# A change to a kernel

A Trainium2 kernel in Tile for eight cores. Each change is traced through the code before it is run; then its result is given, and at the end why.

## The inputs

From the reference program:

~~~python
kernel_name = 'mk_audio_tower_d1_tok_audfeat512_r4_a30714'
~~~

The reference program's inputs, by name, type and shape, before any split over the cores:

~~~text
x: bfloat16 [64, 375, 128]
L0_tok_W: bfloat16 [128, 2048]
L0_tok_b: bfloat16 [128]
L0_attn_w_qkv: bfloat16 [128, 384]
L0_attn_w_out: bfloat16 [128, 128]
L0_attn_b_out: bfloat16 [128]
L0_ffn_w1: bfloat16 [64, 128, 256]
L0_ffn_b1: bfloat16 [64, 256]
L0_ffn_w2: bfloat16 [64, 256, 128]
L0_ffn_b2: bfloat16 [64, 128]
L0_ffn_router_w: bfloat16 [128, 64]
L0_ffn_router_b: bfloat16 [64]
~~~

## The kernel

This version passes the check below.

~~~python
import numpy as np
import ml_dtypes
from concourse import mybir
BF = mybir.dt.bfloat16
F32 = mybir.dt.float32
AF = mybir.ActivationFunctionType
OP = mybir.AluOpType
AX = mybir.AxisListType
NP = 4
NT = 46
TOK = 368
E = 64
H = 256
D = 128
def input_shard_spec():
    return {"x": (("core_a", "core_b", "hbm"), None, None)}
def _consts():
    bf = ml_dtypes.bfloat16
    ident = np.eye(128, dtype=np.float32)
    kmask = np.zeros((128, 8, NT), np.float32)
    for h in range(8):
        kmask[16 * h:16 * h + 16, h, :] = 0.25
    vmask = np.zeros((128, 34), np.float32)
    vmask[0:46, 0:16] = 1.0
    vmask[46:92, 16:32] = 1.0
    vmask[0:46, 32] = 1.0
    vmask[46:92, 33] = 1.0
    allc = np.concatenate([ident, kmask.reshape(128, -1), vmask], axis=1)
    return allc.astype(bf)
def kernel(tc, ins, outs):
    nc = tc.nc
    x, out = ins["x"], outs[0]
    ctab = nc.inline_tensor(_consts(), name="ctab")
    NC_ = 128 + 8 * NT + 34
    NPB = 4
    ET = mybir.EngineType
    GT = 184
    CE = 16
    dcomb = [nc.dram_tensor(f"dcomb{g}", [E, GT], BF) for g in range(2)]
    with tc.sbuf_pool(name="big", bufs=1) as big, tc.sbuf_pool(name="wk", bufs=2) as wk, \
            tc.manual_schedule(engines={ET.PE, ET.Activation, ET.DVE, ET.Pool}):
        cst = big.tile([128, NC_], BF, name="cst")
        ident = cst[:, 0:128]
        kmask = cst[:, 128:128 + 8 * NT]
        vmask = cst[:, 128 + 8 * NT:NC_]
        X = big.tile([96, NP, 8, 128], BF, name="X")
        xT = [big.tile([128, 1032], BF, name=f"xT{j}") for j in range(NP)]
        xTv = [t[:, 0:1024].rearrange("d (r s m) -> d r s m", r=8, s=2) for t in xT]
        xf = x[:, :, :].flatten().rearrange("(r d) -> r d", d=128)
        Wsb = big.tile([128, 2048], BF, name="Wsb")
        wqkv = big.tile([128, 384], BF, name="wqkv")
        wout = big.tile([128, 128], BF, name="wout")
        brow = big.tile([1, 2, 128], BF, name="brow")
        rw = big.tile([128, E], BF, name="rw")
        rbrow = big.tile([1, E], BF, name="rbrow")
        rlast = big.tile([1, E], BF, name="rlast")
        b2sb = big.tile([E, D], BF, name="b2sb")
        w1 = big.tile([128, E, H], BF, name="w1")
        w2 = big.tile([128, E, 2, D], BF, name="w2")
        w1d, w2d, b1d = ins["L0_ffn_w1"], ins["L0_ffn_w2"], ins["L0_ffn_b1"]
        def xrows(b, n):
            return xf[375 * b:375 * b + n, :].rearrange("(m r) d -> m (r d)", r=8)
        def load_x1(s, j):
            nc.sync.dma_start(out=X[48 * s:48 * s + 48, j].rearrange("m r d -> m (r d)"), in_=xrows(2 * j + s, 384))
        wz = big.tile([128, 512], BF, name="wz")
        nc.vector.memset(wz[:], 0.0)
        nc.vector.memset(X[64:96, 3, :, :], 0.0)
        nc.scalar.dma_start(out=cst[:, 0:128], in_=ctab[:, 0:128])
        nc.scalar.dma_start(out=Wsb[:, 0:1024], in_=ins["L0_tok_W"][:, 0:1024])
        nc.scalar.dma_start(out=Wsb[:, 1024:2048], in_=ins["L0_tok_W"][:, 1024:2048])
        nc.scalar.dma_start(out=cst[:, 128:NC_], in_=ctab[:, 128:NC_])
        for j in range(3):
            load_x1(0, j)
            load_x1(1, j)
        load_x1(0, 3)
        nc.sync.dma_start(out=X[48:80, 3].rearrange("m r d -> m (r d)"), in_=xrows(7, 256))
        nc.sync.dma_start(out=X[80:94, 3].rearrange("m r d -> m (r d)"),
                          in_=xf[2625 + 256:2625 + 368, :].rearrange("(m r) d -> m (r d)", r=8))
        nc.sync.dma_start(out=X[94:95, 3, 0:7].rearrange("m r d -> m (r d)"),
                          in_=xf[2625 + 368:3000, :].rearrange("(m r) d -> m (r d)", r=7))
        nc.gpsimd.dma_start(out=brow[:, 0], in_=ins["L0_tok_b"][:].unsqueeze(0))
        nc.gpsimd.dma_start(out=brow[:, 1], in_=ins["L0_attn_b_out"][:].unsqueeze(0))
        nc.gpsimd.dma_start(out=rlast[:], in_=ins["L0_ffn_router_w"][127:128, :])
        nc.gpsimd.dma_start(out=rbrow[:], in_=ins["L0_ffn_router_b"][:].unsqueeze(0))
        nc.gpsimd.dma_start(out=wqkv[:], in_=ins["L0_attn_w_qkv"][:, :])
        nc.gpsimd.dma_start(out=rw[:], in_=ins["L0_ffn_router_w"][:, :])
        nc.gpsimd.dma_start(out=wout[:], in_=ins["L0_attn_w_out"][:, :])
        nc.gpsimd.dma_start(out=b2sb[:], in_=ins["L0_ffn_b2"][:, :])
        lrow = []
        for k in range(NPB):
            lr = wk.tile([1, 8, H], BF, name="lr", tag="cb", bufs=6)
            nc.sync.dma_start(out=lr[:], in_=ins["L0_ffn_w1"][8 * k:8 * k + 8, 127:128, :].rearrange("e d h -> d e h"))
            lrow.append(lr)
        nc.sync.dma_start(out=w1[127:128, :, :], in_=b1d[:, :].unsqueeze(0))
        lbs = {}
        NS = 4
        def load_w1r(k, eng):
            sl = slice(8 * k, 8 * k + 8)
            eng.dma_start(out=w1[0:112, sl], in_=w1d[sl, 0:112, :].rearrange("e d h -> d e h"))
            eng.dma_start(out=w1[112:127, sl], in_=w1d[sl, 112:127, :].rearrange("e d h -> d e h"))
        def load_lb(k, eng):
            lbs[k] = wk.tile([128, 8, H], BF, name="lb", bufs=4)
            eng.dma_start(out=lbs[k][:], in_=w1d[8 * k:8 * k + 8, 127:128, :].rearrange("e d h -> d e h").to_broadcast([128, 8, H]))
        def load_w1(k, eng):
            load_w1r(k, eng)
            if k >= NPB:
                load_lb(k, eng)
        def load_w2(k, eng):
            sl = slice(8 * k, 8 * k + 8)
            eng.dma_start(out=w2[:, sl], in_=w2d[sl].rearrange("e (p c) d -> p e c d", c=2))
        for k in range(NPB):
            lbs[k] = wk.tile([128, 8, H], BF, name="lb", bufs=4)
        for k in range(NS):
            load_w1(k, nc.sync)
            load_w2(k, nc.sync)
        nc.scalar.preload_act_table_set("natural_log_exp_and_others")
        ones = big.tile([1, 128], BF, name="ones")
        nc.vector.memset(ones[:], 1.0)
        x2 = [big.tile([128, 2, 128], BF, name=f"x2_{g}") for g in range(2)]
        eps = big.tile([128, 1], F32, name="eps")
        nc.vector.memset(eps[:], 1e-5)
        mhalf = big.tile([128, 2], F32, name="mhalf")
        nc.vector.memset(mhalf[:], -0.5)
        for j in range(NP):
            nc.vector.memset(xT[j][:, 0:1024].rearrange("d (a m) -> d a m", m=64)[:, :, 48:64], 0.0)
            nc.vector.memset(xT[j][:, 1024:1032], 0.0)
        for g in range(2):
            nc.vector.memset(x2[g][:, :, 127:128], 1.0)
        Vbd = [big.tile([92, 2, 2, 4, 34], BF, name=f"Vbd{g}") for g in range(2)]
        rwp = big.tile([128, E], BF, name="rwp")
        x2T = [big.tile([128, 2, 2, NT], BF, name=f"x2T{g}") for g in range(2)]
        hb = [big.tile([128, 2, 128], BF, name=f"hb{g}") for g in range(2)]
        WT = big.tile([128, 16, 128], BF, name="WT")
        combT = [big.tile([E, 2, 2 * NT], BF, name=f"combT{g}") for g in range(2)]
        ysb = [big.tile([128, GT], BF, name=f"ysb{g}") for g in range(2)]
        osb = [big.tile([92, 2 * D], BF, name=f"osb{g}") for g in range(2)]
        every = [big.tile([92, 8, 2 * D], BF, name=f"every{g}") for g in range(2)]
        nsub = [0]
        def w1_sub(n=1):
            for _ in range(n):
                i = nsub[0]
                if i >= 16:
                    return
                sl = slice(4 * i, 4 * i + 4)
                eng = nc.vector if i >= 12 else nc.gpsimd
                eng.tensor_tensor(w1[0:127, sl], w1[0:127, sl], lbs[i // 2][0:127, 4 * (i % 2):4 * (i % 2) + 4],
                                  op=OP.subtract)
                nsub[0] += 1
        with tc.psum_pool(name="ph", bufs=1) as ph:
            hpt = [ph.tile([128, 512], F32, name=f"hps{g}") for g in range(2)]
            hps = [hpt[j // 2][:, 128 * (j % 2):128 * (j % 2) + 128] for j in range(NP)]
            y = hpt[0][:].rearrange("p (g t) -> p g t", g=2)[:, :, 0:GT]
            T = [dict(), dict()]
            wt = [None]
            def warm(n, w=128):
                for _ in range(n):
                    nc.tensor.matmul(wt[0][:, 0:w], wz[:, 0:128], wz[:, 0:w], start=True, stop=True,
                                     skip_group_check=True)
            pools = [None, None]
            def ptile(g, shape, dt=F32):
                return pools[g].tile(shape, dt, name="p", tag="p")
            def stats(g, nm):
                mv = wk.tile([128, 2, 2], F32, name=nm + "v", bufs=2)
                st = wk.tile([128, 2, 6], F32, name=nm + "s", bufs=2)
                for a in range(2):
                    nc.vector.bn_stats(st[:, a], hps[2 * g + a])
                for a in range(2):
                    nc.vector.bn_aggr(mv[:, a], st[:, a])
                T[g]["mv"] = mv
            def rstd(g, nm):
                r1 = wk.tile([128, 2], F32, name=nm + "m", bufs=2)
                nc.scalar.activation(r1[:], T[g]["mv"][:, :, 1], AF.Ln, bias=eps[:])
                r2 = wk.tile([128, 2], F32, name=nm + "e", bufs=2)
                nc.scalar.activation(r2[:], r1[:], AF.Exp, scale=-0.5)
                T[g]["rs"] = r2
            def rstd_pool(g, nm):
                r1 = wk.tile([128, 2], F32, name=nm + "m", bufs=2)
                nc.gpsimd.tensor_scalar(r1[:], T[g]["mv"][:, :, 1], 1e-5, None, op0=OP.add)
                r2 = wk.tile([128, 2], F32, name=nm + "e", bufs=2)
                nc.gpsimd.tensor_tensor(r2[:], r1[:], mhalf[:], op=OP.pow)
                T[g]["rs"] = r2
            def xpose_w(i):
                pt = ptile(0, [128, 4, 128], BF)
                Wv = Wsb[:].rearrange("e (d p) -> e p d", p=16)
                for q in range(4):
                    nc.tensor.transpose(pt[:, q], Wv[:, 4 * i + q, :], ident[:, :])
                if i % 2 == 1:
                    nc.scalar.copy(WT[:, 4 * i:4 * i + 4], pt[:])
                else:
                    nc.vector.tensor_copy(WT[:, 4 * i:4 * i + 4], pt[:])
            def warm_p(n):
                t = ptile(1, [128, 512])
                for _ in range(n):
                    nc.tensor.matmul(t[:, 0:128], wz[:, 0:128], wz[:, 0:128], start=True, stop=True)
            def s_x(j):
                g = j // 2
                pt = ptile(g, [128, 8, 96], BF)
                for r in range(8):
                    nc.tensor.transpose(pt[:, r], X[:, j, r, :], ident[0:96, 0:96])
                pv = pt[:].rearrange("d r (s m) -> d r s m", s=2)
                if j == 0:
                    nc.vector.tensor_copy(xTv[j][:, :, :, 0:48], pv)
                else:
                    nc.scalar.copy(xTv[j][:, :, :, 0:48], pv)
                nc.vector.memset(xTv[j][:, 7, :, 46:47], 0.0)
            def s_patch(j):
                if True:
                    nc.tensor.matmul(hps[j], ones[:], brow[:, 0], start=(j % 2 == 0), stop=False, skip_group_check=True)
                    for p in range(16):
                        o = 128 * (p % 8) + p // 8
                        nc.tensor.matmul(hps[j], xT[j][:, o:o + 128], WT[:, p], start=False, stop=(p == 15),
                                         skip_group_check=True)
            def s_ln1(g):
                stats(g, "a")
            def s_rs1(g):
                rstd(g, "a")
            def s_nb(g):
                nb = wk.tile([128, 1], F32, name="nb", bufs=4)
                nc.vector.scalar_tensor_tensor(nb[:], T[g]["mv"][:, 1, 0:1], -1.0, T[g]["rs"][:, 1:2], op0=OP.mult, op1=OP.mult)
                T[g]["nb"] = nb
            def norm(g, out0, out1, w):
                s_nb(g)
                nc.vector.tensor_scalar(out0, hps[2 * g][:, 0:w], T[g]["mv"][:, 0, 0:1], T[g]["rs"][:, 0:1],
                                        op0=OP.subtract, op1=OP.mult)
                nc.scalar.activation(out1, hps[2 * g + 1][:, 0:w], AF.Identity, scale=T[g]["rs"][:, 1:2], bias=T[g]["nb"][:])
            def s_st(g, a):
                if a == 0:
                    T[g]["mv"] = wk.tile([128, 2, 2], F32, name="av", bufs=2)
                    T[g]["st"] = wk.tile([128, 2, 6], F32, name="as", bufs=2)
                nc.vector.bn_stats(T[g]["st"][:, a], hps[2 * g + a])
            def s_ag(g):
                for a in range(2):
                    nc.vector.bn_aggr(T[g]["mv"][:, a], T[g]["st"][:, a])
            def s_hn(g):
                hn = wk.tile([128, 2, 128], BF, name="hn", bufs=2)
                norm(g, hn[:, 0], hn[:, 1], 128)
                T[g]["hn"] = hn
            def s_hnT(g):
                pt = ptile(g, [128, 2, 128], BF)
                for a in range(2):
                    nc.tensor.transpose(pt[:, a], T[g]["hn"][:, a], ident[:, :])
                hnT = wk.tile([128, 4, 64], BF, name="hnT", bufs=2)
                nc.scalar.copy(hnT[:].rearrange("p s n -> p (s n)"), pt[:].rearrange("p a n -> p (a n)"))
                T[g]["hnT"] = hnT
            def s_qk(g):
                hf = T[g]["hnT"][:].rearrange("p s n -> p (s n)")
                pq = ptile(g, [128, 2, 256])
                nc.tensor.matmul(pq[:, 1], wqkv[:, 128:256], hf, start=True, stop=True)
                nc.tensor.matmul(pq[:, 0], wqkv[:, 0:128], hf, start=True, stop=True)
                kT = wk.tile([128, 4, 64], BF, name="kT", bufs=2)
                nc.scalar.copy(kT[:].rearrange("p s n -> p (s n)"), pq[:, 1])
                qT = wk.tile([128, 4, 64], BF, name="qT", bufs=2)
                nc.scalar.copy(qT[:].rearrange("p s n -> p (s n)"), pq[:, 0])
                T[g].update(kT=kT, qT=qT)
            def s_hnd(g):
                hnd = wk.tile([128, 4, 2, NT], BF, name="hnd", bufs=2)
                nc.vector.tensor_copy(hnd[:], T[g]["hnT"][:, :, 0:NT].unsqueeze(2).to_broadcast([128, 4, 2, NT]))
                T[g]["hnd"] = hnd
            def s_kbd(g, a):
                if a == 0:
                    T[g]["Kbd"] = [None, None]
                Kbd = wk.tile([128, 2, 8, NT], BF, name="Kbd", bufs=4)
                nc.vector.tensor_tensor(
                    Kbd[:],
                    T[g]["kT"][:, 2 * a:2 * a + 2, 0:NT].unsqueeze(2).to_broadcast([128, 2, 8, NT]),
                    kmask.rearrange("p (h k) -> p h k", h=8).unsqueeze(1).to_broadcast([128, 2, 8, NT]), op=OP.mult)
                T[g]["Kbd"][a] = Kbd
            def s_S(g, a):
                ps = ptile(g, [128, 8, NT])
                for s in range(2):
                    nc.tensor.matmul(ps[64 * s:64 * s + 64].rearrange("p h k -> p (h k)"),
                                     T[g]["qT"][:, 2 * a + s], T[g]["Kbd"][a][:, s].rearrange("p h k -> p (h k)"),
                                     start=True, stop=True)
                T[g]["ps", a] = ps
            def s_mx(g, a):
                mx = wk.tile([128, 8], F32, name="mx", bufs=4)
                nc.vector.tensor_reduce(mx[:], T[g]["ps", a][:], op=OP.max, axis=AX.X)
                T[g]["mx", a] = mx
            def s_sub(g, a):
                sx = wk.tile([128, 8, NT], F32, name="sx", bufs=4)
                nc.vector.tensor_tensor(sx[:], T[g]["ps", a][:], T[g]["mx", a][:].unsqueeze(2).to_broadcast([128, 8, NT]),
                                        op=OP.subtract)
                T[g]["sx", a] = sx
            def s_V(g):
                pv = ptile(g, [92, 4, 128])
                for s in range(4):
                    nc.tensor.matmul(pv[:, s], T[g]["hnd"][:, s].rearrange("p a n -> p (a n)"), wqkv[:, 256:384],
                                     start=True, stop=True, skip_group_check=True)
                T[g]["pv"] = pv
            def s_Vm(g):
                pv = T[g]["pv"]
                nc.vector.tensor_tensor(
                    Vbd[g][:, :, :, :, 0:32].rearrange("p a s g c -> p (a s g) c"),
                    pv[:].rearrange("p s (g c) -> p (s g) c", c=32),
                    vmask[0:92, 0:32].unsqueeze(1).to_broadcast([92, 16, 32]), op=OP.mult)
            def s_exp(g, a):
                P = wk.tile([128, 8 * NT], BF, name="P", bufs=4)
                nc.scalar.activation(P[:], T[g]["sx", a][:].rearrange("p h k -> p (h k)"), AF.Exp)
                T[g]["P", a] = P
            def s_PT(g, a, eng):
                if a == 0:
                    T[g]["PT"] = wk.tile([92, 2, 4, 128], BF, name="PT", bufs=2)
                pp = ptile(g, [92, 4, 128], BF)
                for q in range(4):
                    nc.tensor.transpose(pp[:, q], T[g]["P", a][:, 92 * q:92 * q + 92], ident[:, :])
                if eng == "a":
                    nc.scalar.copy(T[g]["PT"][:, a], pp[:])
                else:
                    nc.vector.tensor_copy(T[g]["PT"][:, a], pp[:])
            def s_PV(g):
                po = ptile(g, [128, 2, 4, 34])
                for a in range(2):
                    for s in range(2):
                        for q in range(4):
                            nc.tensor.matmul(po[64 * s:64 * s + 64, a, q], T[g]["PT"][:, a, q, 64 * s:64 * s + 64],
                                             Vbd[g][:, a, s, q], start=True, stop=True, skip_group_check=True)
                ri = wk.tile([128, 8, 2], F32, name="ri", bufs=2)
                pog = po[:].rearrange("p a q c -> p (a q) c")
                nc.vector.reciprocal(ri[:], pog[:, :, 32:34])
                on = wk.tile([128, 2, 128], BF, name="on", bufs=2)
                nc.vector.tensor_tensor(
                    on[:].rearrange("p a (q b c) -> p (a q) b c", q=4, b=2),
                    pog[:, :, 0:32].rearrange("p g (b c) -> p g b c", b=2),
                    ri[:].unsqueeze(3).to_broadcast([128, 8, 2, 16]), op=OP.mult)
                T[g]["on"] = on
            def s_oT(g):
                pt = ptile(g, [128, 2, 128], BF)
                for a in range(2):
                    nc.tensor.transpose(pt[:, a], T[g]["on"][:, a], ident[:, :])
                oT = wk.tile([128, 2, 128], BF, name="oT", bufs=2)
                nc.scalar.copy(oT[:], pt[:])
                T[g]["oT"] = oT
            def s_bo(g):
                for a in range(2):
                    nc.tensor.matmul(hps[2 * g + a], ones[:], brow[:, 1], start=False, stop=False, skip_group_check=True)
            def s_out(g):
                for a in range(2):
                    nc.tensor.matmul(hps[2 * g + a], T[g]["oT"][:, a], wout[:], start=False, stop=True,
                                     skip_group_check=True)
            def s_ln2(g):
                stats(g, "b")
            def s_rs2(g):
                rstd(g, "b")
            def s_x2(g):
                norm(g, x2[g][:, 0, 0:127], x2[g][:, 1, 0:127], 127)
            def s_x2T(g):
                pt = ptile(g, [128, 2, 2, 64], BF)
                for a in range(2):
                    nc.tensor.transpose(pt[:, a].rearrange("p s n -> p (s n)"), x2[g][:, a], ident[:, :])
                nc.vector.tensor_copy(x2T[g][:], pt[:, :, :, 0:NT])
                nc.scalar.copy(hb[g][:], hpt[g][:, 0:256].rearrange("p (a d) -> p a d", a=2))
            def s_logit(g):
                pl = ptile(g, [92, 2, E])
                for a in range(2):
                    nc.tensor.matmul(pl[:, a], x2T[g][:, a].rearrange("p s n -> p (s n)"), rwp[:], start=True, stop=True,
                                     skip_group_check=True)
                nm = wk.tile([92, 2], F32, name="nm", bufs=2)
                nc.vector.tensor_reduce(nm[:], pl[:], op=OP.max, axis=AX.X, negate=True)
                nl = wk.tile([92, 2, E], F32, name="nl", bufs=2)
                nc.vector.tensor_scalar(nl[:], pl[:], -1.0, None, op0=OP.mult)
                T[g].update(nl=nl, pl=pl, nm=nm)
            def s_e1(g):
                e1 = wk.tile([92, 2, E], F32, name="e1", bufs=2)
                sm = wk.tile([92, 2], F32, name="sm", bufs=2)
                for a in range(2):
                    nc.scalar.activation(e1[:, a], T[g]["pl"][:, a], AF.Exp, bias=T[g]["nm"][:, a:a + 1],
                                         accum_out=sm[:, a:a + 1])
                T[g].update(e1=e1, sm=sm)
            def s_th1(g):
                nh = wk.tile([92, 2], F32, name="nh", bufs=1)
                nc.vector.tensor_scalar(nh[:], T[g]["nm"][:], 0.5, None, op0=OP.mult)
                th = wk.tile([92, 2, E], F32, name="th", bufs=2)
                for a in range(2):
                    nc.scalar.activation(th[:, a], T[g]["pl"][:, a], AF.Tanh, bias=nh[:, a:a + 1], scale=0.5)
                T[g]["th"] = th
            def s_th2(g, nm):
                th = T[g]["th"]
                nc.vector.tensor_scalar(th[:], th[:], -1.0, 1.0, op0=OP.mult, op1=OP.add)
                re = wk.tile([92, 2, E], F32, name="re", bufs=2)
                nc.vector.reciprocal(re[:], th[:])
                ex = wk.tile([92, 2, E], F32, name=nm, bufs=2)
                nc.vector.tensor_scalar(ex[:], re[:], 2.0, -1.0, op0=OP.mult, op1=OP.add)
                T[g][nm] = ex
            def s_th3(g):
                sm = wk.tile([92, 2], F32, name="sm", bufs=2)
                nc.vector.tensor_reduce(sm[:], T[g]["e1"][:], op=OP.add, axis=AX.X)
                r1 = wk.tile([92, 2], F32, name="r1", bufs=2)
                nc.vector.reciprocal(r1[:], sm[:])
                nc.vector.tensor_scalar(r1[:], r1[:], 0.5, None, op0=OP.mult)
                r2 = wk.tile([92, 2], F32, name="r2", bufs=2)
                nc.vector.tensor_scalar(r2[:], r1[:], -1.0, None, op0=OP.mult)
                th = wk.tile([92, 2, E], F32, name="th", bufs=2)
                for a in range(2):
                    nc.scalar.activation(th[:, a], T[g]["e1"][:, a], AF.Tanh, scale=r1[:, a:a + 1], bias=r2[:, a:a + 1])
                T[g]["th"] = th
            def s_top(g, rnd):
                nl = T[g]["nl"]
                m8 = wk.tile([92, 2, 8], F32, name="m8", bufs=4)
                for a in range(2):
                    nc.vector.max(m8[:, a], nl[:, a])
                if rnd == 2:
                    nc.vector.memset(m8[:, :, 6:8], 3.0e38)
                for a in range(2):
                    nc.vector.match_replace(nl[:, a], m8[:, a], nl[:, a], -3.0e38)
            def s_top0(g):
                s_top(g, 0)
            def s_r(g):
                r1 = wk.tile([92, 2], F32, name="r1", bufs=2)
                nc.vector.reciprocal(r1[:], T[g]["sm"][:])
                r2 = wk.tile([92, 2], F32, name="r2", bufs=2)
                nc.vector.tensor_scalar(r2[:], r1[:], -1.0, None, op0=OP.mult)
                T[g].update(r1=r1, r2=r2)
            def s_z(g):
                r1, r2 = T[g]["r1"], T[g]["r2"]
                z = wk.tile([92, 2, E], F32, name="z", bufs=2)
                for a in range(2):
                    nc.scalar.activation(z[:, a], T[g]["e1"][:, a], AF.Exp, scale=r1[:, a:a + 1], bias=r2[:, a:a + 1])
                T[g]["z"] = z
            def s_top1(g):
                s_top(g, 1)
            def s_top2(g):
                s_top(g, 2)
            def s_comb(g):
                cw = wk.tile([92, 2, E], F32, name="cw", bufs=2)
                cs = wk.tile([92, 2], F32, name="cs", bufs=2)
                for a in range(2):
                    nc.vector.scalar_tensor_tensor(cw[:, a], T[g]["nl"][:, a], -1.0e38, T[g]["z"][:, a], op0=OP.is_gt,
                                                   op1=OP.mult, accum_out=cs[:, a:a + 1])
                rc = wk.tile([92, 2], F32, name="rc", bufs=2)
                nc.vector.reciprocal(rc[:], cs[:])
                cmb = wk.tile([92, 2, E], BF, name="cmb", bufs=2)
                nc.vector.tensor_tensor(cmb[:], cw[:], rc[:].unsqueeze(2).to_broadcast([92, 2, E]), op=OP.mult)
                T[g]["cmb"] = cmb
            def s_combT(g):
                pc = ptile(1, [E, 2, 92], BF)
                for a in range(2):
                    nc.tensor.transpose(pc[:, a], T[g]["cmb"][:, a], ident[0:92, 0:92])
                nc.vector.tensor_copy(combT[g][:], pc[:])
                nc.sync.dma_start(out=dcomb[g][:, :], in_=combT[g][:].rearrange("e a t -> e (a t)"))
            cbs = {}
            def s_cb(g, lo, hi):
                cb = wk.tile([128, CE, GT], BF, name="cb", tag="cb", bufs=6)
                nc.sync.dma_start(out=cb[:, 0:hi - lo], in_=dcomb[g][lo:hi, :].unsqueeze(0).to_broadcast([128, hi - lo, GT]))
                for e in range(lo, hi):
                    cbs[(g, e)] = (cb, e - lo)
            def s_y0(g):
                yg = y[:, g]
                nc.tensor.matmul(yg, b2sb[:], combT[g][:].rearrange("e a t -> e (a t)"), start=(g == 0), stop=False,
                                 skip_group_check=True)
                iv = ident.rearrange("p (s n) -> p s n", s=2)[:, :, 0:NT]
                for a in range(2):
                    nc.tensor.matmul(y[:, g, 92 * a:92 * a + 92], hb[g][:, a], iv, start=False, stop=False,
                                     skip_group_check=True)
            stages = [s_patch, s_ln1, s_rs1, s_hn, s_hnT, s_qk, s_kbd, s_S, s_V, s_exp, s_PT, s_PV, s_oT, s_out,
                      s_ln2, s_rs2, s_x2, s_x2T, s_logit, s_top0, s_z, s_top1, s_top2, s_comb]
            with tc.psum_pool(name="pB", bufs=2) as pB:
                pools[1] = pB
                with tc.psum_pool(name="pA", bufs=3) as pA, tc.psum_pool(name="pW", bufs=1) as pW:
                    wt[0] = pW.tile([128, 512], F32, name="wt")
                    pools[0] = pA
                    for k in range(NPB):
                        nc.gpsimd.partition_broadcast(lbs[k][:].rearrange("p e h -> p (e h)"),
                                                      lrow[k][:].rearrange("p e h -> p (e h)"))
                    warm(5, 512)
                    s_x(0)
                    warm(2, 512)
                    s_x(1)
                    warm(2, 512)
                    xpose_w(0)
                    xpose_w(1)
                    xpose_w(2)
                    xpose_w(3)
                    nc.vector.tensor_copy(
                        Vbd[0][:, :, :, :, 32:34].rearrange("p a s g c -> p (a s g) c"),
                        vmask[0:92, 32:34].unsqueeze(1).to_broadcast([92, 16, 2]))
                    nc.vector.tensor_copy(
                        Vbd[1][:, :, :, :, 32:34].rearrange("p a s g c -> p (a s g) c"),
                        vmask[0:92, 32:34].unsqueeze(1).to_broadcast([92, 16, 2]))
                    pr = ptile(0, [128, E])
                    nc.tensor.matmul(pr[:], ones[:], rlast[:], start=True, stop=True)
                    nc.vector.tensor_tensor(rwp[:], rw[:], pr[:], op=OP.subtract)
                    nc.sync.dma_start(out=rwp[127:128, :], in_=rbrow[:])
                    s_x(2)
                    s_x(3)
                    load_w1(4, nc.sync)
                    load_w2(4, nc.sync)
                    load_w1r(5, nc.sync)
                    w1_sub(10)
                    for j in range(NP):
                        s_patch(j)
                    s_ln1(0)
                    s_rs1(0)
                    s_hn(0)
                    s_st(1, 0)
                    s_hnT(0)
                    warm(6)
                    s_st(1, 1)
                    s_ag(1)
                    s_hnd(0)
                    s_qk(0)
                    warm(10)
                    s_rs1(1)
                    s_kbd(0, 0)
                    s_kbd(0, 1)
                    s_S(0, 0)
                    s_S(0, 1)
                    s_hn(1)
                    s_mx(0, 0)
                    s_V(0)
                    s_hnT(1)
                    s_sub(0, 0)
                    s_mx(0, 1)
                    s_exp(0, 0)
                    s_bo(0)
                    s_qk(1)
                    warm(6)
                    s_sub(0, 1)
                    s_Vm(0)
                    s_PT(0, 0, "v")
                    warm(6)
                    s_exp(0, 1)
                    s_PT(0, 1, "v")
                    warm(6)
                    s_hnd(1)
                    s_kbd(1, 0)
                    s_PV(0)
                    warm(4)
                    s_kbd(1, 1)
                    s_S(1, 0)
                    s_oT(0)
                    warm(5)
                    s_mx(1, 0)
                    s_out(0)
                    s_bo(1)
                    s_ln2(0)
                    s_rs2(0)
                    s_sub(1, 0)
                    s_S(1, 1)
                    warm(16)
                    s_x2(0)
                    s_mx(1, 1)
                    s_x2T(0)
                    warm(4)
                    s_exp(1, 0)
                    s_sub(1, 1)
                    s_logit(0)
                    warm(5)
                    s_e1(0)
                    s_exp(1, 1)
                    s_r(0)
                    s_top0(0)
                    s_z(0)
                    s_top1(0)
                    s_top2(0)
                    s_comb(0)
                with tc.psum_pool(name="pf", bufs=2) as pf:
                    Bst = [lambda: (s_V(1), s_Vm(1)), lambda: s_PT(1, 0, "a"), lambda: s_PT(1, 1, "v"), lambda: s_PV(1), lambda: s_oT(1),
                           lambda: s_out(1), lambda: (s_ln2(1), rstd_pool(1, "b")), lambda: s_x2(1), lambda: s_x2T(1),
                           lambda: s_logit(1), lambda: (s_th1(1), s_top0(1)), lambda: s_th2(1, "e1"), lambda: s_th3(1),
                           lambda: s_top1(1), lambda: s_th2(1, "z"), lambda: s_top2(1), lambda: s_comb(1), lambda: s_combT(1)]
                    items = [(g, i) for g in range(2) for i in range(E // 2)]
                    NI = len(items)
                    NPE = 4
                    G = {}
                    G2 = {}
                    CP = {}
                    mp = [0]
                    qp = [0]
                    def mult(n):
                        g, i = items[n]
                        if n < NPE:
                            cbe = CP.pop(n)[:]
                        else:
                            cb, o = cbs[(g, 2 * i)]
                            cbe = cb[:, o:o + 2].rearrange("p e t -> p (e t)")
                        g2 = wk.tile([128, 2, 2 * GT], BF, name="g2", bufs=4)
                        nc.vector.tensor_tensor(g2[:], G.pop(n)[:], cbe.unsqueeze(1).to_broadcast([128, 2, 2 * GT]), op=OP.mult)
                        G2[n] = g2
                    def cpm(n):
                        g, i = items[n]
                        cp = ptile(1, [128, 2 * GT])
                        for q in range(2):
                            nc.tensor.matmul(cp[:, GT * q:GT * q + GT], ident[0:E, 2 * i + q:2 * i + q + 1].to_broadcast([E, 128]),
                                             combT[g][:].rearrange("e a t -> e (a t)"), start=True, stop=True,
                                             skip_group_check=True)
                        CP[n] = cp
                    def mm1(n):
                        g, i = items[n]
                        hh = pf.tile([128, 2, 512], F32, name="hh")
                        for q in range(2):
                            for c in range(2):
                                nc.tensor.matmul(hh[:, c, GT * q:GT * q + GT],
                                                 w1[:, 2 * i + q, :].rearrange("d (p c) -> d c p", c=2)[:, c],
                                                 x2T[g][:].rearrange("p a s n -> p (a s n)"), start=True, stop=True,
                                                 skip_group_check=True)
                        gt = wk.tile([128, 2, 2 * GT], BF, name="g", bufs=6)
                        nc.scalar.activation(gt[:], hh[:, :, 0:2 * GT], AF.Gelu)
                        G[n] = gt
                    def mm2(n):
                        g, i = items[n]
                        g2 = G2.pop(n)
                        if i == 0:
                            s_y0(g)
                        for q in range(2):
                            for c in range(2):
                                nc.tensor.matmul(y[:, g], w2[:, 2 * i + q, c], g2[:, c, GT * q:GT * q + GT], start=False,
                                                 stop=(i == E // 2 - 1 and q == 1 and c == 1), skip_group_check=True)
                    def fin1(g):
                        nc.scalar.copy(ysb[g][:], y[:, g])
                    def fin2(g):
                        po = ptile(1, [92, 2, D], BF)
                        for k in range(2):
                            nc.tensor.transpose(po[:, k], ysb[g][:].rearrange("d (i k) -> d k i", k=2)[:, k], ident[:, :])
                        nc.vector.tensor_copy(osb[g][:], po[:].rearrange("p k d -> p (k d)"))
                    for n in range(NI + 8):
                        if n >= 2 and n % 4 != 3 and Bst:
                            Bst.pop(0)()
                        if n < NI:
                            mm1(n)
                        if n == 1:
                            warm_p(12)
                            s_combT(0)
                        while mp[0] <= min(n - 1, NI - 1):
                            m = mp[0]
                            if m < NPE:
                                cpm(m)
                            mult(m)
                            mp[0] += 1
                        while qp[0] <= min(n - (2 if n < 6 or n >= NI else 3), NI - 1):
                            mm2(qp[0])
                            if qp[0] == 31:
                                fin1(0)
                            if qp[0] == 33:
                                fin2(0)
                            qp[0] += 1
                        if n == 1:
                            load_lb(5, nc.sync)
                            s_cb(0, 2 * NPE, 16)
                            s_cb(0, 16, 32)
                            load_w2(5, nc.sync)
                            s_cb(0, 32, 48)
                            load_w1(6, nc.sync)
                            s_cb(0, 48, 56)
                            load_w1(7, nc.sync)
                            load_w2(6, nc.sync)
                            s_cb(0, 56, 64)
                            load_w2(7, nc.sync)
                            w1_sub(2)
                        elif n in (19, 20, 23, 25):
                            w1_sub(1)
                        if n > 1 and not Bst and (1, 0) not in cbs:
                            for k in range(4):
                                s_cb(1, CE * k, CE * k + CE)
                        if mp[0] == NI and qp[0] == NI:
                            break
                    fin1(1)
                    fin2(1)
        ov = out[:, :, :].flatten().rearrange("(r g i f) -> g i r f", r=8, g=2, f=2 * D) if len(out.shape) == 3 else \
            out[:, :].flatten().rearrange("(r g i f) -> g i r f", r=8, g=2, f=2 * D)
        with tc.collective(replica_groups=[list(range(8))], shared_outs=[every[0][:], every[1][:]], sems=2) as cc:
            for g in range(2):
                sem = cc.sems[g]
                inc = cc.remote_dma_broadcast_einops(every[g][:], osb[g][:], remote_sem=sem, repeat="R p f -> S p R f")
                cc.wait_inc(sem, inc, acquire=[every[g][:]])
        for g in range(2):
            nc.sync.dma_start(out=ov[g], in_=every[g][:])
~~~

## The check

Each version is built for the chip and then run in the instruction-level simulator with its race detector on. The run must end, and the outputs must be finite and agree with the reference within bounds. A version can fail by a data race, a semaphore race, a deadlock, NaN or inf, wrong values, a read of memory that it has not written, or a refusal by the build. The simulator fills memory that was never written with NaN and refuses most reads of bytes that still belong to an earlier tile. Tile gives a tile its slot at its first write; tiles of one tag take their slots in the order in which the code first writes them, while other ready work may be reordered; a deadlock over slots is found when the kernel is built. The race detector takes semaphore waits and drains, with what follows from them, as order. Queue order serves between TensorE's matmuls and transposes, except in the row-tile case below; on another engine it does not order a compute instruction's write after an earlier compute instruction's read, whatever the distance. It also counts as data races, when nothing orders them, two engines on one PSUM bank and 32-partition quadrant, reads included; two matmuls from different row tiles of one tiling mode into one bank and quadrant; and two Pool instructions in which different Q7 cores both read or both write the same 16 partitions, the cores being counted from each operand's start partition. A wait on an engine's compute instruction covers its earlier compute instructions. Most reads of SBUF or PSUM bytes last written under another tensor's name are refused, padding included.

## Change 1, to the kernel above

~~~diff
--- before.py
+++ after.py
@@ -65,33 +65,26 @@
         wz = big.tile([128, 512], BF, name="wz")
         nc.vector.memset(wz[:], 0.0)
         nc.vector.memset(X[64:96, 3, :, :], 0.0)
+        lrow = w2[0:1, 32:64].rearrange("p e c d -> p (e c d)")
+        nc.gpsimd.dma_start(out=lrow.rearrange("p (e h) -> p e h", h=H), in_=w1d[0:32, 127:128, :].rearrange("e d h -> d e h"))
         nc.scalar.dma_start(out=cst[:, 0:128], in_=ctab[:, 0:128])
         nc.scalar.dma_start(out=Wsb[:, 0:1024], in_=ins["L0_tok_W"][:, 0:1024])
-        nc.scalar.dma_start(out=Wsb[:, 1024:2048], in_=ins["L0_tok_W"][:, 1024:2048])
+        nc.scalar.dma_start(out=brow[:, 0], in_=ins["L0_tok_b"][:].unsqueeze(0))
         nc.scalar.dma_start(out=cst[:, 128:NC_], in_=ctab[:, 128:NC_])
-        for j in range(3):
-            load_x1(0, j)
-            load_x1(1, j)
+        nc.scalar.dma_start(out=wqkv[:], in_=ins["L0_attn_w_qkv"][:, :])
+        load_x1(0, 0)
+        nc.sync.dma_start(out=Wsb[:, 1024:2048], in_=ins["L0_tok_W"][:, 1024:2048])
+        load_x1(1, 0)
+        load_x1(0, 1)
+        load_x1(1, 1)
+        load_x1(0, 2)
+        load_x1(1, 2)
         load_x1(0, 3)
         nc.sync.dma_start(out=X[48:80, 3].rearrange("m r d -> m (r d)"), in_=xrows(7, 256))
         nc.sync.dma_start(out=X[80:94, 3].rearrange("m r d -> m (r d)"),
                           in_=xf[2625 + 256:2625 + 368, :].rearrange("(m r) d -> m (r d)", r=8))
         nc.sync.dma_start(out=X[94:95, 3, 0:7].rearrange("m r d -> m (r d)"),
                           in_=xf[2625 + 368:3000, :].rearrange("(m r) d -> m (r d)", r=7))
-        nc.gpsimd.dma_start(out=brow[:, 0], in_=ins["L0_tok_b"][:].unsqueeze(0))
-        nc.gpsimd.dma_start(out=brow[:, 1], in_=ins["L0_attn_b_out"][:].unsqueeze(0))
-        nc.gpsimd.dma_start(out=rlast[:], in_=ins["L0_ffn_router_w"][127:128, :])
-        nc.gpsimd.dma_start(out=rbrow[:], in_=ins["L0_ffn_router_b"][:].unsqueeze(0))
-        nc.gpsimd.dma_start(out=wqkv[:], in_=ins["L0_attn_w_qkv"][:, :])
-        nc.gpsimd.dma_start(out=rw[:], in_=ins["L0_ffn_router_w"][:, :])
-        nc.gpsimd.dma_start(out=wout[:], in_=ins["L0_attn_w_out"][:, :])
-        nc.gpsimd.dma_start(out=b2sb[:], in_=ins["L0_ffn_b2"][:, :])
-        lrow = []
-        for k in range(NPB):
-            lr = wk.tile([1, 8, H], BF, name="lr", tag="cb", bufs=6)
-            nc.sync.dma_start(out=lr[:], in_=ins["L0_ffn_w1"][8 * k:8 * k + 8, 127:128, :].rearrange("e d h -> d e h"))
-            lrow.append(lr)
-        nc.sync.dma_start(out=w1[127:128, :, :], in_=b1d[:, :].unsqueeze(0))
         lbs = {}
         NS = 4
         def load_w1r(k, eng):
@@ -112,7 +105,16 @@
             lbs[k] = wk.tile([128, 8, H], BF, name="lb", bufs=4)
         for k in range(NS):
             load_w1(k, nc.sync)
+            if k == 0:
+                nc.sync.dma_start(out=w1[127:128, :, :], in_=b1d[:, :].unsqueeze(0))
+                nc.sync.dma_start(out=brow[:, 1], in_=ins["L0_attn_b_out"][:].unsqueeze(0))
             load_w2(k, nc.sync)
+            if k == 0:
+                nc.sync.dma_start(out=rlast[:], in_=ins["L0_ffn_router_w"][127:128, :])
+                nc.sync.dma_start(out=rbrow[:], in_=ins["L0_ffn_router_b"][:].unsqueeze(0))
+                nc.sync.dma_start(out=rw[:], in_=ins["L0_ffn_router_w"][:, :])
+                nc.sync.dma_start(out=wout[:], in_=ins["L0_attn_w_out"][:, :])
+                nc.sync.dma_start(out=b2sb[:], in_=ins["L0_ffn_b2"][:, :])
         nc.scalar.preload_act_table_set("natural_log_exp_and_others")
         ones = big.tile([1, 128], BF, name="ones")
         nc.vector.memset(ones[:], 1.0)
@@ -142,9 +144,8 @@
                 if i >= 16:
                     return
                 sl = slice(4 * i, 4 * i + 4)
-                eng = nc.vector if i >= 12 else nc.gpsimd
-                eng.tensor_tensor(w1[0:127, sl], w1[0:127, sl], lbs[i // 2][0:127, 4 * (i % 2):4 * (i % 2) + 4],
-                                  op=OP.subtract)
+                nc.gpsimd.tensor_tensor(w1[0:127, sl], w1[0:127, sl], lbs[i // 2][0:127, 4 * (i % 2):4 * (i % 2) + 4],
+                                        op=OP.subtract)
                 nsub[0] += 1
         with tc.psum_pool(name="ph", bufs=1) as ph:
             hpt = [ph.tile([128, 512], F32, name=f"hps{g}") for g in range(2)]
@@ -192,13 +193,13 @@
                 t = ptile(1, [128, 512])
                 for _ in range(n):
                     nc.tensor.matmul(t[:, 0:128], wz[:, 0:128], wz[:, 0:128], start=True, stop=True)
-            def s_x(j):
+            def s_x(j, eng):
                 g = j // 2
                 pt = ptile(g, [128, 8, 96], BF)
                 for r in range(8):
                     nc.tensor.transpose(pt[:, r], X[:, j, r, :], ident[0:96, 0:96])
                 pv = pt[:].rearrange("d r (s m) -> d r s m", s=2)
-                if j == 0:
+                if eng == "v":
                     nc.vector.tensor_copy(xTv[j][:, :, :, 0:48], pv)
                 else:
                     nc.scalar.copy(xTv[j][:, :, :, 0:48], pv)
@@ -219,6 +220,11 @@
                 nc.vector.scalar_tensor_tensor(nb[:], T[g]["mv"][:, 1, 0:1], -1.0, T[g]["rs"][:, 1:2], op0=OP.mult, op1=OP.mult)
                 T[g]["nb"] = nb
             def norm(g, out0, out1, w):
+                if g == 0:
+                    for a, o in ((0, out0), (1, out1)):
+                        nc.vector.tensor_scalar(o, hps[2 * g + a][:, 0:w], T[g]["mv"][:, a, 0:1], T[g]["rs"][:, a:a + 1],
+                                                op0=OP.subtract, op1=OP.mult)
+                    return
                 s_nb(g)
                 nc.vector.tensor_scalar(out0, hps[2 * g][:, 0:w], T[g]["mv"][:, 0, 0:1], T[g]["rs"][:, 0:1],
                                         op0=OP.subtract, op1=OP.mult)
@@ -460,14 +466,13 @@
                     pools[0] = pA
                     for k in range(NPB):
                         nc.gpsimd.partition_broadcast(lbs[k][:].rearrange("p e h -> p (e h)"),
-                                                      lrow[k][:].rearrange("p e h -> p (e h)"))
+                                                      lrow[:, 8 * H * k:8 * H * k + 8 * H])
                     warm(5, 512)
-                    s_x(0)
-                    warm(2, 512)
-                    s_x(1)
+                    s_x(0, "v")
                     warm(2, 512)
                     xpose_w(0)
                     xpose_w(1)
+                    s_x(1, "a")
                     xpose_w(2)
                     xpose_w(3)
                     nc.vector.tensor_copy(
@@ -476,91 +481,91 @@
                     nc.vector.tensor_copy(
                         Vbd[1][:, :, :, :, 32:34].rearrange("p a s g c -> p (a s g) c"),
                         vmask[0:92, 32:34].unsqueeze(1).to_broadcast([92, 16, 2]))
+                    w1_sub(8)
+                    s_patch(0)
+                    s_x(2, "v")
+                    s_patch(1)
+                    s_ln1(0)
+                    s_x(3, "v")
+                    s_rs1(0)
+                    s_patch(2)
+                    s_hn(0)
+                    s_hnT(0)
+                    s_patch(3)
+                    s_qk(0)
+                    s_hnd(0)
+                    warm(6)
+                    s_kbd(0, 0)
+                    s_kbd(0, 1)
+                    s_S(0, 0)
+                    s_S(0, 1)
+                    s_V(0)
+                    warm(6)
+                    s_mx(0, 0)
+                    s_mx(0, 1)
+                    s_sub(0, 0)
+                    s_exp(0, 0)
+                    s_sub(0, 1)
+                    s_exp(0, 1)
+                    s_st(1, 0)
+                    s_st(1, 1)
+                    s_ag(1)
+                    s_rs1(1)
+                    s_bo(0)
+                    s_Vm(0)
+                    warm(4)
+                    s_PT(0, 0, "v")
+                    warm(5)
+                    s_PT(0, 1, "v")
+                    s_hn(1)
+                    warm(5)
+                    s_PV(0)
+                    s_hnT(1)
+                    warm(4)
+                    s_oT(0)
+                    s_qk(1)
+                    warm(4)
+                    s_out(0)
+                    s_bo(1)
+                    s_hnd(1)
+                    s_ln2(0)
+                    s_rs2(0)
                     pr = ptile(0, [128, E])
                     nc.tensor.matmul(pr[:], ones[:], rlast[:], start=True, stop=True)
                     nc.vector.tensor_tensor(rwp[:], rw[:], pr[:], op=OP.subtract)
                     nc.sync.dma_start(out=rwp[127:128, :], in_=rbrow[:])
-                    s_x(2)
-                    s_x(3)
                     load_w1(4, nc.sync)
                     load_w2(4, nc.sync)
                     load_w1r(5, nc.sync)
-                    w1_sub(10)
-                    for j in range(NP):
-                        s_patch(j)
-                    s_ln1(0)
-                    s_rs1(0)
-                    s_hn(0)
-                    s_st(1, 0)
-                    s_hnT(0)
-                    warm(6)
-                    s_st(1, 1)
-                    s_ag(1)
-                    s_hnd(0)
-                    s_qk(0)
-                    warm(10)
-                    s_rs1(1)
-                    s_kbd(0, 0)
-                    s_kbd(0, 1)
-                    s_S(0, 0)
-                    s_S(0, 1)
-                    s_hn(1)
-                    s_mx(0, 0)
-                    s_V(0)
-                    s_hnT(1)
-                    s_sub(0, 0)
-                    s_mx(0, 1)
-                    s_exp(0, 0)
-                    s_bo(0)
-                    s_qk(1)
-                    warm(6)
-                    s_sub(0, 1)
-                    s_Vm(0)
-                    s_PT(0, 0, "v")
-                    warm(6)
-                    s_exp(0, 1)
-                    s_PT(0, 1, "v")
-                    warm(6)
-                    s_hnd(1)
                     s_kbd(1, 0)
-                    s_PV(0)
+                    warm(12)
+                    s_x2(0)
+                    s_kbd(1, 1)
+                    s_x2T(0)
+                    s_S(1, 0)
                     warm(4)
-                    s_kbd(1, 1)
-                    s_S(1, 0)
-                    s_oT(0)
-                    warm(5)
-                    s_mx(1, 0)
-                    s_out(0)
-                    s_bo(1)
-                    s_ln2(0)
-                    s_rs2(0)
-                    s_sub(1, 0)
+                    s_logit(0)
                     s_S(1, 1)
-                    warm(16)
-                    s_x2(0)
-                    s_mx(1, 1)
-                    s_x2T(0)
-                    warm(4)
-                    s_exp(1, 0)
-                    s_sub(1, 1)
-                    s_logit(0)
-                    warm(5)
                     s_e1(0)
-                    s_exp(1, 1)
+                    s_top0(0)
                     s_r(0)
-                    s_top0(0)
                     s_z(0)
                     s_top1(0)
                     s_top2(0)
                     s_comb(0)
                 with tc.psum_pool(name="pf", bufs=2) as pf:
-                    Bst = [lambda: (s_V(1), s_Vm(1)), lambda: s_PT(1, 0, "a"), lambda: s_PT(1, 1, "v"), lambda: s_PV(1), lambda: s_oT(1),
-                           lambda: s_out(1), lambda: (s_ln2(1), rstd_pool(1, "b")), lambda: s_x2(1), lambda: s_x2T(1),
-                           lambda: s_logit(1), lambda: (s_th1(1), s_top0(1)), lambda: s_th2(1, "e1"), lambda: s_th3(1),
-                           lambda: s_top1(1), lambda: s_th2(1, "z"), lambda: s_top2(1), lambda: s_comb(1), lambda: s_combT(1)]
+                    Bst = {
+                        6: lambda: s_mx(1, 0), 7: lambda: (s_sub(1, 0), s_exp(1, 0)), 8: lambda: s_mx(1, 1),
+                        9: lambda: (s_sub(1, 1), s_exp(1, 1)), 10: lambda: (s_V(1), s_Vm(1)),
+                        11: lambda: s_PT(1, 0, "v"), 12: lambda: s_PT(1, 1, "v"), 14: lambda: s_PV(1),
+                        16: lambda: s_oT(1), 17: lambda: s_out(1), 18: lambda: (s_ln2(1), rstd_pool(1, "b")),
+                        20: lambda: s_x2(1), 21: lambda: s_x2T(1), 22: lambda: s_logit(1),
+                        23: lambda: (s_th1(1), s_top0(1)), 24: lambda: s_th2(1, "e1"), 25: lambda: s_th3(1),
+                        26: lambda: s_top1(1), 27: lambda: s_th2(1, "z"), 28: lambda: (s_top2(1), s_comb(1)),
+                        29: lambda: s_combT(1)}
                     items = [(g, i) for g in range(2) for i in range(E // 2)]
                     NI = len(items)
-                    NPE = 4
+                    PEI = set(range(5)) | {32, 33, 34}
                     G = {}
                     G2 = {}
                     CP = {}
@@ -568,7 +573,7 @@
                     qp = [0]
                     def mult(n):
                         g, i = items[n]
-                        if n < NPE:
+                        if n in PEI:
                             cbe = CP.pop(n)[:]
                         else:
                             cb, o = cbs[(g, 2 * i)]
@@ -613,20 +618,21 @@
                             nc.tensor.transpose(po[:, k], ysb[g][:].rearrange("d (i k) -> d k i", k=2)[:, k], ident[:, :])
                         nc.vector.tensor_copy(osb[g][:], po[:].rearrange("p k d -> p (k d)"))
                     for n in range(NI + 8):
-                        if n >= 2 and n % 4 != 3 and Bst:
-                            Bst.pop(0)()
+                        if n in Bst:
+                            Bst[n]()
                         if n < NI:
                             mm1(n)
                         if n == 1:
-                            warm_p(12)
+                            warm_p(6)
                             s_combT(0)
+                            cpm(0)
                         while mp[0] <= min(n - 1, NI - 1):
                             m = mp[0]
-                            if m < NPE:
+                            if m in PEI and m > 0:
                                 cpm(m)
                             mult(m)
                             mp[0] += 1
-                        while qp[0] <= min(n - (2 if n < 6 or n >= NI else 3), NI - 1):
+                        while qp[0] <= min(n - (2 if n >= NI else 3), NI - 1):
                             mm2(qp[0])
                             if qp[0] == 31:
                                 fin1(0)
@@ -635,21 +641,21 @@
                             qp[0] += 1
                         if n == 1:
                             load_lb(5, nc.sync)
-                            s_cb(0, 2 * NPE, 16)
+                            s_cb(0, 10, 16)
                             s_cb(0, 16, 32)
                             load_w2(5, nc.sync)
                             s_cb(0, 32, 48)
                             load_w1(6, nc.sync)
-                            s_cb(0, 48, 56)
+                            s_cb(0, 48, 64)
+                            load_w2(6, nc.sync)
                             load_w1(7, nc.sync)
-                            load_w2(6, nc.sync)
-                            s_cb(0, 56, 64)
                             load_w2(7, nc.sync)
                             w1_sub(2)
-                        elif n in (19, 20, 23, 25):
-                            w1_sub(1)
-                        if n > 1 and not Bst and (1, 0) not in cbs:
-                            for k in range(4):
+                        elif n == 18:
+                            w1_sub(6)
+                        if n == 29:
+                            s_cb(1, 6, 16)
+                            for k in range(1, 4):
                                 s_cb(1, CE * k, CE * k + CE)
                         if mp[0] == NI and qp[0] == NI:
                             break
~~~

### Trace

1. The diff, in order.
 - `lrow` becomes a view of `w2[0:1, 32:64]`, filled by one Pool-queue DMA. The four `lr` tiles of tag `cb` go.
 - Loads of `Wsb`, `brow`, `wqkv`, `rlast`, `rbrow`, `rw`, `wout`, `b2sb` and `w1[127:128]` move between queues.
 - `w1_sub` runs on Pool only.
 - `s_x` takes an engine, and `norm` for g=0 uses DVE for both halves.
 - `partition_broadcast` reads slices of `lrow`.
 - The stage order before `pf` is rewritten. `s_S(1, 0)` and `s_S(1, 1)` stay before `pf`, but their `s_mx`, `s_sub` and `s_exp` leave.
 - `Bst` becomes a dict keyed by n, with those stages at 6 to 9.
 - `PEI` replaces `NPE`; `cpm(0)` moves to n=1; `warm_p(12)` becomes 6.
 - The mm2 lag, `s_cb` ranges and `w1_sub` trips change.

2. `lrow`: `w2[0:1, 32:64]` holds 32·2·128 = 8192 elements, viewed as 32 rows of 256. The source `w1d[0:32, 127:128, :]` gives [1, 32, 256], so the shapes agree. The broadcasts read 2048 elements each for k = 0 to 3, ending at 8192. Could a later load overwrite the row before the broadcast reads it? The first load into experts 32 to 63 is `load_w2(4, nc.sync)`, written after the broadcasts in the code. The access is to the same tensor `w2`, so the write-after-read dependency is tracked. Closed, and the name under which the bytes were written is the same.

3. The moved DMAs: each still writes its tile before the first reader in code order. `brow[:, 0]` is on the scalar queue ahead of `s_patch(0)`, and `rlast`, `rw` and `rbrow` precede the `pr` block. `w1[127:128]` is disjoint from rows 0:127 that `load_w1r` writes. Closed.

4. `w1_sub` and the `lb` slots. The first call, `w1_sub(8)`, takes i = 0 to 7 and consumes lbs 0 to 3. Only then does `load_w1(4)` write lb 4, and lbs 5, 6, 7 at n=1 take the other three of four slots. `w1_sub(2)` at n=1 does i = 8, 9 (experts 32 to 39), read by mm1 at n = 16 to 19. `w1_sub(6)` at n=18 does i = 10 to 15 (experts 40 to 63), first read at n=20. Every expert is corrected before its read. Each Pool instruction starts at partition 0, so cores and partitions stay aligned. Closed.

5. `cb` ranges. Group 0: PEI covers n = 0 to 4, experts 0 to 9, and `s_cb(0, 10, 16)` begins at 10. Group 1: 32, 33, 34 cover experts 0 to 5, and `s_cb(1, 6, 16)` begins at 6. There are eight tiles on six slots. The seventh and eighth, at n=29, reuse the tiles of experts 10 to 15 and 16 to 31, whose mults are coded by n=16. `combT[1]` is produced at the start of n=29, ahead of `s_cb(1, ...)` and of `cpm(32)` at n=33. `cpm(0)` fills `CP[0]` before `mult(0)` pops it, since the loop calls `cpm` only for `m > 0`. Closed.

6. `pA`, three slots. `s_S(0, 0)`, `s_S(0, 1)` and `s_V(0)` fill all three. The next `ptile(0)` is in `s_PT(0, 0, "v")`, after `s_sub(0, 0)`, `s_sub(0, 1)` and `s_Vm(0)` in code order, none of which needs the new tile. Closed. In banks: ph 2 + pB 2 + pA 3 + pW 1 = 8, then ph 2 + pB 2 + pf 4 = 8.

7. `pB`, two slots of tag `p`, taken by every `ptile(1, ...)`. In code order before `pf`: `s_x(2)`, `s_x(3)`, `s_hnT(1)`, `s_qk(1)`, `s_S(1, 0)`, `s_S(1, 1)`. Each of the first four is copied out at once. `s_S` stores `T[g]["ps", a] = ps`, and its readers are `s_mx` and `s_sub`. These now stand at `6: lambda: s_mx(1, 0), 7: lambda: (s_sub(1, 0), ...)`, and 8 and 9 for a=1. So on entry to `pf` both slots of `pB` hold live score tiles, one until n=7 and the other until n=9.

8. Does anything take a `pB` tile before n=7? At n=1: `warm_p(6)` opens with `t = ptile(1, [128, 512])` and writes it by matmul. `s_combT(0)` then takes `pc = ptile(1, ...)`, `cpm(0)` takes `cp`, and `cpm(1)` to `cpm(4)` follow by n=5. The first of these needs the slot of `ps` (1,0), which is released only after `s_sub(1, 0)` on DVE.

9. Can DVE reach `s_sub(1, 0)` while TensorE waits? Both engines are inside `tc.manual_schedule(engines={ET.PE, ET.Activation, ET.DVE, ET.Pool})`, which keeps them in code order. On DVE, ahead of `s_mx(1, 0)` and `s_sub(1, 0)`, stand the `combT[0]` copy of `s_combT(0)`, which reads `pc`, and `mult(0)` to `mult(4)`, which read `cp`. All those tiles are written by TensorE behind `warm_p`. TensorE waits for the slot, the slot waits for DVE, and DVE waits for TensorE. The cycle closes. Another slot of the pool cannot serve, since the second holds `ps` (1,1), read last at n=9.

10. Was the older order free of this? There `s_mx`/`s_sub` of (1,0) and (1,1) all came before `pf`, so both `pB` slots were free at `warm_p(12)`. The change alone makes the tiles outlive n=1.

11. Remaining places. `norm` for g=0 reads `hps` on DVE with scalars per half; both outputs are written. `s_patch(1)` follows `s_patch(0)` in one bank with start only on j even, and `s_ln1(0)` comes after both. With n=6 the mm2 lag is uniform at 3, and `G2` with four buffers holds at most n-3 to n-1. `g` has six. Nothing further.

12. Weighing: the slot cycle at n=1 holds on every schedule that keeps the four engines in code order, and it is met when slots are assigned, while the kernel is being built. No data fault found competes with it. The forecast is a deadlock over the two `pB` slots; the remaining doubt is only whether DVE could be reordered past the copy of `pc`.

Verdict before the run: it deadlocks (chance of passing: 4 in 100).

### Result

The version deadlocked.

~~~text
concourse.bass_interp.DeadlockException: Deadlock detected!
Tile p_646 (needed by I-647, InstMatmult from kernel.py::195) is waiting for a slot of tag 'p' (without tag= or offset=, a tile's tag is its name) of pool 'pB' (bufs=2); all of that tag's slots are held by p_575, p_589.
If the tiles on a line above must be live at the same time, raise bufs= for their tag or give some of them another tag.
Core 0, ins I-648, InstMatmult from kernel.py::195 deadlocked waiting for instruction I-647, InstMatmult from kernel.py::195 to start in instruction I-648
Core 0, ins I-649, InstMatmult from kernel.py::195 deadlocked waiting for instruction I-648, InstMatmult from kernel.py::195 to start in instruction I-649
Core 0, ins I-654, InstMatmult from kernel.py::443 deadlocked waiting for instruction I-652, InstMatmult from kernel.py::195 to start in instruction I-654
Core 0, ins I-654, InstMatmult from kernel.py::443 deadlocked waiting for instruction I-647, InstMatmult from kernel.py::195 to start in instruction I-654
Core 0, ins I-655, InstMatmult from kernel.py::443 deadlocked waiting for instruction I-654, InstMatmult from kernel.py::443 to start in instruction I-655
Core 0, ins I-656, InstTensorCopy from kernel.py::444 deadlocked waiting for instruction I-654, InstMatmult from kernels/tile_ow
~~~

## Trying a fix

Steps 7 to 9 found it: `p_646`, the `warm_p` tile first written by I-647, needs a `pB` slot. `p_575` and `p_589` are the score tiles of `s_S(1, 0)` and `s_S(1, 1)`, whose readers the change moved to n=6 to 9. The producers must move with them.

~~~diff
--- before.py
+++ after.py
@@ -543,8 +543,6 @@
                     s_kbd(1, 1)
                     s_x2T(0)
-                    s_S(1, 0)
                     warm(4)
                     s_logit(0)
-                    s_S(1, 1)
                     s_e1(0)
                     s_top0(0)
@@ -556,5 +554,6 @@
                 with tc.psum_pool(name="pf", bufs=2) as pf:
                     Bst = {
-                        6: lambda: s_mx(1, 0), 7: lambda: (s_sub(1, 0), s_exp(1, 0)), 8: lambda: s_mx(1, 1),
+                        6: lambda: (s_S(1, 0), s_mx(1, 0)), 7: lambda: (s_sub(1, 0), s_exp(1, 0)),
+                        8: lambda: (s_S(1, 1), s_mx(1, 1)),
                         9: lambda: (s_sub(1, 1), s_exp(1, 1)), 10: lambda: (s_V(1), s_Vm(1)),
                         11: lambda: s_PT(1, 0, "v"), 12: lambda: s_PT(1, 1, "v"), 14: lambda: s_PV(1),
~~~

Both `pB` slots are free at n=1, and `cpm(4)` and `mult(4)` stand at n=5, before the first score tile at n=6. Each score tile is read out one trip after its write, so at most one is held. `qT` has two buffers and `Kbd` four, enough for both groups. No bank is added. The remaining risk is a second fault that the build stop hid, in the moved loads or the new order; none was found in the recount. Chance of passing: 85 in 100.

The patched version passed the check.

The pass confirms that the cycle over `pB` is gone and that no second fault stood behind it in the check; the patched version was not run on a chip. The patch cures the fault. It gives up issuing the two score products before `pf`, but keeps the later `s_mx`, `s_sub` and `s_exp`. Another place was to put `s_mx` and `s_sub` for g=1 back before `pf`, which would undo that part of the change.

## Why change 1 failed

The first half of the rule comes from the message: a tile whose tag has all its slots held must wait until one is released. A slot is released only after the last use of its tile. If the last use of every tile that holds a slot stands, on an engine kept in code order, behind work that needs the waiting tile, nothing can move. Before the change the `s_mx` and `s_sub` calls of g=1 all stood ahead of `pf`, so both slots were free at `warm_p(12)`.

On a chip. The build stops while the instructions are being ordered, so no program exists and nothing reaches a chip.

The trace in hindsight. Steps 7 to 9 decided it. The message shows the request waiting for its slot and a copy behind the transposes that follow it; that the release stands behind that copy on DVE is read from the code.

Step 1 has two slips that do not touch the verdict. The load of `w1[127:128]` was on the sync queue before and stays there, only later in the code. `cpm(0)` already ran at n=1, so it only leaves the `while` loop. Step 11 is false in "the mm2 lag is uniform at 3": the code has `2 if n >= NI else 3`, so the lag is 2 from n=64. Its bound on `G2` still holds, with at most three of four buffers live.

Step 9 took code order on the four engines from the name `manual_schedule`, whose definition is not printed. Step 12 left open whether DVE could pass the copy of `pc`; the deadlock fits that it could not. The patched version passed with the other lines of the change as they stood, which agrees with what steps 2 to 6 closed.

To carry over. When a change moves the last use of a tile later, or a request for its tag earlier, and the engines keep code order, count the live tiles of that pool and tag at each request. Where all slots are held, check whether the engine that would free one first waits for the one asking.
